# A change to a kernel

A Trainium2 kernel in raw Bass. Each change is traced through the code before it is run; then its result is given, and at the end why.

## The inputs

From the reference program:

~~~python
kernel_name = 'mk_gnn_preln_d1_gnn_r8_a548f8'
~~~

The reference program's inputs, by name, type and shape:

~~~text
x: float32 [6250, 256]
src: int32 [206250]
dst: int32 [206250]
edge_attr_32: float32 [206250, 32]
L0_gnn_W_n2m: float32 [128, 256]
L0_gnn_W_r2m: float32 [128, 32]
L0_gnn_Wl: float32 [128, 128]
L0_gnn_bl: float32 [128]
L0_gnn_Wr: float32 [128, 128]
L0_gnn_br: float32 [128]
L0_gnn_We: float32 [128, 128]
L0_gnn_att: float32 [8, 16]
L0_gnn_bias: float32 [128]
L0_gnn_W_m2n: float32 [256, 128]
~~~

## The kernel

This version passes the check below. Parts that the changes do not touch are left out, as marked.

~~~python
from contextlib import ExitStack
import numpy as np
import concourse.bass as bass
from concourse import mybir
FP32, BF16, I32 = mybir.dt.float32, mybir.dt.bfloat16, mybir.dt.int32
ALU, ACT, AX = mybir.AluOpType, mybir.ActivationFunctionType, mybir.AxisListType
P = 128
N, D_NODE, D_MSG, D_RBF, HEADS = 6250, 256, 128, 32, 8
D_HEAD = D_MSG // HEADS
E = 206250
TILES = 4
GROUP = TILES * P
GROUPS = -(-E // GROUP)
OVERLAP = GROUPS * GROUP - E
WINDOWS = -(-N // P)
LAST_ROWS = N - (WINDOWS - 1) * P
STEPS = GROUPS + WINDOWS - 1
CHUNKS = -(-GROUPS // P)
ROW = D_MSG + HEADS
PARTS = 3
HC = D_HEAD + 1
MSG = HEADS * HC
CNT = MSG + 1
AGG = CNT + D_RBF
MAXIMA = TILES * HEADS
FILLED = 72
BIG = 2.0 ** 100
NO_NODE = 1 << 20
EPS = 1e-5
SLOPE = 0.2
RING = 8
UNROLL = 16
META = 3 * TILES
XCHUNKS = 6
WRING = 4
FB = 7
FBATCH = WINDOWS // FB
assert FB * FBATCH == WINDOWS
def sweep(eng, start, lo, hi, end, ring, unroll):
    rounds = (hi - lo) // unroll
    for k in range(start, lo):
        yield k, k % ring, k // ring
    with eng.Fori(0, rounds) as b:
        for i in range(lo, lo + unroll):
            yield b * unroll + i, i % ring, b * (unroll // ring) + i // ring
    for k in range(lo + rounds * unroll, end):
        yield k, k % ring, k // ring
def inside(j, count):
    return not isinstance(j, int) or 0 <= j < count
def one(k):
    return slice(k, k + 1) if isinstance(k, int) else bass.DynSlice(k, 1)
def parts_of(parts, w, i):
    return parts[:, one(w), i].rearrange("p a d -> p (a d)")
def settled(eng, value):
    return value if isinstance(value, int) else eng.snap(eng.to_reg(value))
def high(words):
    return words.bitcast(BF16).rearrange("p (c two) -> p c two", two=2)[:, :, 1]
def at(tile, w):
    if isinstance(w, int):
        return tile[:, w]
    return tile[:, bass.DynSlice(w, 1), :].rearrange("p a d -> p (a d)")
def gat_kernel(nc, x, src, dst, edge_attr, W_n2m, W_r2m, Wl, bl, Wr, br, We, att, bias, W_m2n, out):
    xl_table = nc.dram_tensor("xl_table", (WINDOWS * P, ROW), FP32, kind="Internal").ap()
    both_table = nc.dram_tensor("both_table", (WINDOWS * P, ROW), FP32, kind="Internal").ap()
    meta_dram = nc.dram_tensor("meta_dram", (GROUPS, P, META), I32, kind="Internal").ap()
    starts_dram = nc.dram_tensor("starts_dram", (GROUPS, TILES, P), FP32, kind="Internal").ap()
    with ExitStack() as ctx:
        def sb(name, shape, dt=FP32):
            return ctx.enter_context(nc.sbuf_tensor(name, shape, dt))
        xr_parts = sb("xr_parts", [P, WINDOWS, PARTS, ROW], BF16)
        ident = sb("ident", [P, P])
        ident16 = sb("ident16", [P, P], BF16)
        iota_n = sb("iota_n", [P, P])
        att_relu = sb("att_relu", [P, D_MSG])
        Wc_diag = sb("Wc_diag", [P, TILES * ROW])
        W_outT = sb("W_outT", [P, D_NODE])
        bias_col = sb("bias_col", [P, 1])
        base_tab = sb("base_tab", [P, STEPS])
        win_tab = sb("win_tab", [1, STEPS], I32)
        grp_tab = sb("grp_tab", [1, STEPS], I32)
        edge_tab = sb("edge_tab", [1, STEPS], I32)
        banks = ctx.enter_context(nc.psum_tensor("banks", [P, 8, 512], FP32))
        prologue(nc, banks, xl_table, meta_dram, starts_dram,
                 (x, src, dst, W_n2m, W_r2m, Wl, bl, Wr, br, We, att, bias, W_m2n),
                 both_table, xr_parts, ident, ident16, iota_n, att_relu, Wc_diag, W_outT, bias_col,
                 base_tab, win_tab, grp_tab, edge_tab)
        acc = sb("acc", [P, WINDOWS, AGG])
        node_max = sb("node_max", [P, WINDOWS, HEADS])
        edge_loop(nc, banks, xl_table, meta_dram, starts_dram, edge_attr,
                  xr_parts, ident, ident16, iota_n, att_relu, Wc_diag, base_tab, win_tab, grp_tab, edge_tab,
                  acc, node_max)
        finale(nc, banks, x, xl_table, both_table, ident, att_relu, Wc_diag, W_outT, bias_col,
               acc, node_max, out)
def prologue(nc, banks, xl_table, meta_dram, starts_dram, inputs,
# ... lines 95 to 97 left out
    full_w = WINDOWS - 1
    xc = full_w // XCHUNKS
    full_g = GROUPS - 1
    with ExitStack() as ctx:
        def sb(name, shape, dt=FP32):
            return ctx.enter_context(nc.sbuf_tensor(name, shape, dt))
        def sem(name):
            return ctx.enter_context(nc.semaphore(name))
# ... lines 106 to 148 left out
        hT = sb("hT", [P, 2, D_NODE])
        x_in = [sem(f"x_in{i}") for i in range(XCHUNKS + 1)]
        flags_out = [sem(f"flags_out{i}") for i in (0, 1)]
        lr_out = [sem(f"lr_out{i}") for i in range(WRING)]
# ... lines 153 to 174 left out
        def _(sp):
            xw = x[0:full_w * P, :].rearrange("(w p) d -> p w d", p=P)
            for c in range(XCHUNKS):
                sp.dma_start(x_sb[:, c * xc:(c + 1) * xc, :], xw[:, c * xc:(c + 1) * xc, :]).then_inc(x_in[c], 16)
            sp.wait_ge(x_tail_zero, 1)
            sp.dma_start(x_sb[0:LAST_ROWS, full_w, :], x[full_w * P:N, :]).then_inc(x_in[XCHUNKS], 16)
            for c in range(CHUNKS):
                r = min(P, GROUPS - c * P)
                sp.wait_ge(flags_ready, c + 1)
                sp.dma_start(meta_dram[c * P:c * P + r], meta_b[0:r, c % 2]).then_inc(flags_out[c % 2], 16)
                sp.dma_start(starts_dram[c * P:c * P + r], starts_b[0:r, c % 2]).then_inc(flags_out[c % 2], 16)
            for w, s, _ in sweep(sp, 0, WRING, WINDOWS, WINDOWS, WRING, WRING):
                sp.wait_ge(lr_ready, w + 1)
                sp.dma_start(xl_table[bass.DynSlice(w * P, P), :], lr_sb[:, s, 0:ROW]).then_inc(lr_out[s], 16)
                sp.wait_ge(both_ready, w + 1)
                sp.dma_start(both_table[bass.DynSlice(w * P, P), :], both[:, s]).then_inc(lr_out[s], 16)
            for i in (0, 1):
                sp.wait_ge(flags_out[i], 32 * (CHUNKS // 2))
            for s in range(WRING):
                sp.wait_ge(lr_out[s], 32 * (-(-(WINDOWS - s) // WRING)))
        @block.gpsimd
        def _(pool):
            nc.gpsimd.memset(ones[:], 1.0).then_inc(ones_ready, 1)
            nc.gpsimd.memset(ident[:], 0.0).then_inc(ident_zero, 1)
            nc.gpsimd.memset(x_sb[:, full_w, :], 0.0).then_inc(x_tail_zero, 1)
            nc.gpsimd.memset(masked[:], NO_NODE).then_inc(mask_ready, 1)
            nc.gpsimd.iota(iota_ni[:], pattern=[[1, P]], base=0, channel_multiplier=0).then_inc(iotas_int, 1)
            nc.gpsimd.iota(iota_si[:], pattern=[[1, STEPS]], base=0, channel_multiplier=0).then_inc(iotas_int, 1)
            nc.gpsimd.iota(iota_wi[:], pattern=[[0, 1]], base=0, channel_multiplier=1).then_inc(iotas_int, 1)
            pool.wait_ge(ident_zero, 1)
            nc.gpsimd.affine_select(out=ident[:], in_=ident[:], compare_op=ALU.not_equal, fill=1.0, base=0,
                                    pattern=[[-1, P]], channel_multiplier=1).then_inc(ident_ready, 1)
            nc.gpsimd.memset(Wc_diag[:], 0.0).then_inc(diag_zero, 1)
            pool.wait_ge(ident_ready, 1)
            nc.gpsimd.tensor_copy(ident16[:], ident[:]).then_inc(ident16_ready, 1)
            for w, s, r in sweep(pool, 0, WRING, WINDOWS, WINDOWS, WRING, WRING):
                pool.wait_ge(lr_ready, w + 1)
                if inside(w - WRING, WINDOWS):
                    pool.wait_ge(lr_out[s], r * 32)
                nc.gpsimd.tensor_tensor(both[:, s], lr_sb[:, s, 0:ROW], lr_sb[:, s, ROW:], ALU.add
                                        ).then_inc(both_ready, 1)
        @block.scalar
        def _(act):
            for c in range(CHUNKS):
                r = min(P, full_g - c * P)
                for to, of in ((src_i, src), (dst_i, dst)):
                    act.dma_start(to[0:r, c], of[c * P * GROUP:(c * P + r) * GROUP].rearrange("(g k) -> g k", k=GROUP)
                                  ).then_inc(groups_in, 16)
            tail = full_g - (CHUNKS - 1) * P
            act.dma_start(src_i[tail:tail + 1, CHUNKS - 1], src[E - GROUP:E].rearrange("(a k) -> a k", a=1)
                          ).then_inc(groups_in, 16)
            act.dma_start(dst_i[tail:tail + 1, CHUNKS - 1, OVERLAP:], dst[E - GROUP + OVERLAP:E].rearrange(
                "(a k) -> a k", a=1)).then_inc(groups_in, 16)
            act.wait_ge(mask_ready, 1)
            act.dma_start(dst_i[tail:tail + 1, CHUNKS - 1, 0:OVERLAP], masked[:]).then_inc(groups_in, 16)
            act.dma_start(lasts_i[0:1, 0:full_g], dst[0:full_g * GROUP].rearrange("(g k) -> k g", k=GROUP)[
                GROUP - 1:GROUP, :], allow_slow_non_contiguous=True).then_inc(lasts_in, 16)
            act.dma_start(lasts_i[0:1, full_g:GROUPS], dst[E - 1:E].rearrange("(a k) -> a k", a=1)
                          ).then_inc(lasts_in, 16)
            act.dma_start(W1[:], W_n2m).then_inc(weights_in, 16)
            for i, w in enumerate((Wl, Wr, We)):
                act.dma_start(Wlre[:, i], w).then_inc(weights_in, 16)
            for t in range(TILES):
                act.dma_start(Wr2m[:, t], W_r2m).then_inc(weights_in, 16)
            act.dma_start(Wout[:], W_m2n.rearrange("(c p) m -> p c m", p=P)).then_inc(weights_in, 16)
            act.dma_start(lr_row[0:1, 0:D_MSG], bl.rearrange("(a k) -> a k", a=1)).then_inc(weights_in, 16)
            act.dma_start(lr_row[0:1, D_MSG:], br.rearrange("(a k) -> a k", a=1)).then_inc(weights_in, 16)
            act.dma_start(att_row[0:1, :].rearrange("a (h d) -> a h d", h=HEADS),
                          att.rearrange("(a h) d -> a h d", a=1)).then_inc(weights_in, 16)
            act.dma_start(bias_col[:], bias.rearrange("(p a) -> p a", a=1)).then_inc(weights_in, 16)
            act.wait_ge(var_done, 1)
            nc.scalar.activation(std[:], var_eps[:], ACT.Sqrt).then_inc(std_done, 1)
            act.wait_ge(shift_done, 1)
            for w, s, _ in sweep(act, -2, WRING, WINDOWS - 2, WINDOWS + 2, WRING, WRING):
                if inside(w + 2, WINDOWS):
                    if inside(w, WINDOWS):
                        act.wait_ge(hT_done, w + 1)
                    nc.scalar.activation(h[:, s % 2], at(x_sb, w + 2), ACT.Relu, bias=shift[:, one(w + 2)],
                                         scale=rstd[:, one(w + 2)]).then_inc(h_ready, 1)
                if inside(w - 1, WINDOWS):
                    act.wait_ge(lr_ready, w)
                    nc.scalar.activation(parts_of(xr_parts, w - 1, 0), lr_sb[:, (s - 1) % WRING, ROW:], ACT.Copy
                                         ).then_inc(hi_ready, 1)
                if inside(w - 2, WINDOWS):
                    act.wait_ge(rest_ready, w - 1)
                    nc.scalar.activation(parts_of(xr_parts, w - 2, 1), rest[:, (s - 2) % WRING], ACT.Copy
                                         ).then_inc(mid_ready, 1)
        @block.tensor
        def _(pe):
            pe.wait_ge(ident_ready, 1)
            pe.wait_ge(weights_in, 16 * n_weights)
            pe.wait_ge(ones_ready, 1)
            for i in range(3):
                nc.tensor.transpose(wps[0][:, i * P:(i + 1) * P], Wlre[:, i], ident[:]).then_inc(wT_done, 1)
            for i in range(2):
                nc.tensor.transpose(wps[1][:, i * P:(i + 1) * P], Wout[:, i], ident[:]).then_inc(wT_done, 1)
            pe.wait_ge(lasts_ready, 1)
            nc.tensor.matmul(cps[0:WINDOWS, 0:GROUPS], ones[0:1, 0:WINDOWS], lasts[:], start=True, stop=True
                             ).then_inc(lasts_spread, 1)
            pe.wait_ge(wT_ready, 2)
            for c in range(2):
                for i in range(2):
                    nc.tensor.matmul(wps[0][:, (2 * c + i) * P:(2 * c + i + 1) * P], W1[:, c * P:(c + 1) * P],
                                     WlreT[:, i], start=True, stop=True).then_inc(w_prod, 1)
            nc.tensor.matmul(wps[1][:, 0:D_MSG], Wr2m[:].rearrange("p t k -> p (t k)"), WlreT[:, 2],
                             start=True, stop=True).then_inc(w_prod, 1)
            nc.tensor.matmul(wps[1][:, D_MSG:2 * D_MSG], ones[0:1, :], att_row[:], start=True, stop=True
                             ).then_inc(w_prod, 1)
            pe.wait_ge(begun_ready, 1)
            nc.tensor.matmul(cps[:, 0:STEPS], ones[0:WINDOWS, :], begun[:], start=True, stop=True
                             ).then_inc(walk_spread, 1)
            pe.wait_ge(w_share, 1)
            w_of = Wall[:].rearrange("p b r -> p (b r)")
            nc.tensor.matmul(wps[1][:, 0:2 * ROW], ones[0:1, :], w_of[0:1, 4 * ROW:6 * ROW], start=True, stop=True
                             ).then_inc(bias_spread, 1)
            for w, s, _ in sweep(pe, -1, WRING, WINDOWS - 2, WINDOWS, WRING, WRING):
                if inside(w + 1, WINDOWS):
                    n = (s + 1) % 2
                    pe.wait_ge(h_ready, w + 2)
                    if inside(w - 1, WINDOWS):
                        pe.wait_ge(hT_ready, w)
                    nc.tensor.transpose(hT_ps[n][:, 0:P], h[:, n, 0:P], ident[:])
                    nc.tensor.transpose(hT_ps[n][:, P:2 * P], h[:, n, P:2 * P], ident[:]).then_inc(hT_done, 1)
                if inside(w, WINDOWS):
                    pe.wait_ge(hT_ready, w + 1)
                    if inside(w - 2, WINDOWS):
                        pe.wait_ge(lr_ready, w - 1)
                    lr = proj_ps[s % 2][:, 0:2 * ROW]
                    nc.tensor.matmul(lr, hT[:, s % 2, 0:P], w_of[:, 0:2 * ROW], start=True, stop=False)
                    nc.tensor.matmul(lr, hT[:, s % 2, P:2 * P], w_of[:, 2 * ROW:4 * ROW], start=False, stop=True
                                     ).then_inc(proj_done, 1)
        @block.vector
        def _(dve):
            def stats(windows):
                for w in windows:
                    if w % xc == 0:
                        dve.wait_ge(x_in[w // xc], 16)
                    nc.vector.bn_stats(bn[:, w], x_sb[:, w]).then_inc(bn_done, 1)
                    if w:
                        dve.wait_ge(bn_done, w)
                        nc.vector.bn_aggr(mv[:, w - 1], bn[:, w - 1]).then_inc(mv_done, 1)
            dve.wait_ge(iotas_int, 3)
            nc.vector.tensor_copy(iota_n[:], iota_ni[:]).then_inc(iotas_ready, 1)
            nc.vector.tensor_copy(iota_s[:], iota_si[:]).then_inc(iotas_ready, 1)
            nc.vector.tensor_copy(iota_w[:], iota_wi[:]).then_inc(iotas_ready, 1)
            dve.wait_ge(iotas_ready, 3)
            nc.vector.tensor_scalar(bound_w[:], iota_w[:], float(P), None, ALU.mult).then_inc(iotas_ready, 1)
            stats(range(2 * xc))
            dve.wait_ge(groups_in, 16 * (2 * CHUNKS + 3))
            for c in range(CHUNKS):
                r = min(P, GROUPS - c * P)
                m = meta_b[0:r, c % 2]
                if c >= 2:
                    dve.wait_ge(flags_out[c % 2], 32 * (c // 2))
                d = m[:, :, TILES:2 * TILES].bitcast(FP32)
                e = m[:, :, 2 * TILES:META].bitcast(FP32)
                nc.vector.tensor_copy(m[:, :, 0:TILES], src_i[0:r, c].rearrange("g (p t) -> g p t", t=TILES)
                                      ).then_inc(meta_ready, 1)
                nc.vector.tensor_copy(d, dst_i[0:r, c].rearrange("g (p t) -> g p t", t=TILES)).then_inc(meta_ready, 1)
                nc.vector.memset(e[:, P - 1, :], BIG).then_inc(meta_ready, 1)
                nc.vector.memset(starts_b[0:r, c % 2, :, 0], 0.0).then_inc(meta_ready, 1)
                dve.wait_ge(meta_ready, 4 * c + 4)
                nc.vector.tensor_tensor(e[:, 0:P - 1, :], d[:, 1:P, :], d[:, 0:P - 1, :], ALU.not_equal
                                        ).then_inc(runs_ready, 1)
                dve.wait_ge(runs_ready, c + 1)
                nc.vector.tensor_scalar(starts_b[0:r, c % 2, :, 1:P].rearrange("g t p -> g p t"), e[:, 0:P - 1, :],
                                        -BIG, None, ALU.mult).then_inc(starts_ready, 1)
                dve.wait_ge(starts_ready, c + 1)
                nc.vector.tensor_scalar(e[:, 0:P - 1, :], e[:, 0:P - 1, :], BIG, None, ALU.mult).then_inc(flags_ready, 1)
            dve.wait_ge(lasts_in, 32)
            nc.vector.tensor_copy(lasts[:], lasts_i[:]).then_inc(lasts_ready, 1)
            dve.wait_ge(wT_done, 5)
            nc.vector.tensor_copy(WlreT[:].rearrange("p i d -> p (i d)"), wps[0][:, 0:3 * P]).then_inc(wT_ready, 1)
            nc.vector.tensor_copy(W_outT[:], wps[1][:, 0:2 * P]).then_inc(wT_ready, 1)
            stats(range(2 * xc, WINDOWS))
            dve.wait_ge(bn_done, WINDOWS)
            nc.vector.bn_aggr(mv[:, WINDOWS - 1], bn[:, WINDOWS - 1]).then_inc(mv_done, 1)
            dve.wait_ge(mv_done, WINDOWS)
            nc.vector.tensor_scalar(var_eps[:], mv[:, :, 1], EPS, None, ALU.add).then_inc(var_done, 1)
            dve.wait_ge(std_done, 1)
            nc.vector.reciprocal(rstd[:], std[:]).then_inc(rstd_done, 1)
            dve.wait_ge(rstd_done, 1)
            nc.vector.scalar_tensor_tensor(out=shift[:], in0=mv[:, :, 0], scalar=-1.0, in1=rstd[:],
                                           op0=ALU.mult, op1=ALU.mult).then_inc(shift_done, 1)
            dve.wait_ge(lasts_spread, 1)
            dve.wait_ge(iotas_ready, 4)
            nc.vector.tensor_scalar(below[:], cps[0:WINDOWS, 0:GROUPS], bound_w[0:WINDOWS], None, ALU.is_lt
                                    ).then_inc(counted, 1)
            dve.wait_ge(counted, 1)
            nc.vector.reduce_sum(count[:], below[:], AX.X).then_inc(counted, 1)
            dve.wait_ge(counted, 2)
            nc.vector.tensor_scalar(first[:], count[:], float(GROUPS - 1), None, ALU.min).then_inc(clipped, 1)
            dve.wait_ge(clipped, 1)
            nc.vector.tensor_tensor(first_step[:], first[:], iota_w[0:WINDOWS], ALU.add).then_inc(first_ready, 1)
            dve.wait_ge(first_ready, 1)
            nc.vector.tensor_scalar(begun[:], iota_s[:], first_step[:], None, ALU.is_ge).then_inc(begun_ready, 1)
            dve.wait_ge(w_prod, 6)
            dve.wait_ge(diag_zero, 1)
            nc.vector.memset(Wall[:, 4:6], 0.0).then_inc(w_copied, 1)
            nc.vector.tensor_copy(Wall[:, 0:4, 0:D_MSG], wps[0][:, 0:4 * P].rearrange("p (b d) -> p b d", b=4)
                                  ).then_inc(w_copied, 1)
            nc.vector.tensor_copy(Wall[:, 6, 0:D_MSG], wps[1][:, 0:D_MSG]).then_inc(w_copied, 1)
            nc.vector.tensor_copy(att_bc[:], wps[1][:, D_MSG:2 * D_MSG]).then_inc(w_copied, 1)
            nc.vector.tensor_scalar(att_relu[:], wps[1][:, D_MSG:2 * D_MSG], 1.0 - SLOPE, None, ALU.mult
                                    ).then_inc(w_copied, 1)
            dve.wait_ge(w_copied, 5)
            nc.vector.tensor_copy(Wall[0:1, 4:6, 0:D_MSG], lr_row[:].rearrange("p (b d) -> p b d", b=2)
                                  ).then_inc(w_copied, 1)
            dve.wait_ge(w_copied, 6)
            nc.vector.tensor_tensor(Watt[:], Wall[:, :, 0:D_MSG], att_bc[:].unsqueeze(1).broadcast_to([P, 7, D_MSG]),
                                    ALU.mult).then_inc(w_att, 1)
            dve.wait_ge(w_att, 1)
            nc.vector.tensor_reduce(Wshare[:], Watt[:].rearrange("p b (h d) -> p b h d", h=HEADS), AX.X, ALU.add
                                    ).then_inc(w_sum, 1)
            dve.wait_ge(w_sum, 1)
            nc.vector.tensor_scalar(Wall[:, :, D_MSG:ROW], Wshare[:], SLOPE, None, ALU.mult).then_inc(w_share, 1)
            dve.wait_ge(w_share, 1)
            for t in range(TILES):
                q = slice(t * D_RBF, (t + 1) * D_RBF)
                nc.vector.tensor_copy(Wc_diag[q, t * ROW:(t + 1) * ROW], Wall[q, 6]).then_inc(w_ready, 1)
            dve.wait_ge(walk_spread, 1)
            nc.vector.tensor_scalar(base_tab[:], cps[:, 0:STEPS], -1.0, float(P), ALU.add, ALU.mult).then_inc(tabs_ready, 1)
            nc.vector.tensor_scalar(walk[0:1, 0], cps[0:1, 0:STEPS], -1.0, None, ALU.add).then_inc(walk_done, 1)
            dve.wait_ge(walk_done, 1)
            nc.vector.tensor_copy(win_tab[:], walk[0:1, 0]).then_inc(tabs_ready, 1)
            nc.vector.tensor_tensor(walk[0:1, 1], iota_s[0:1, :], walk[0:1, 0], ALU.subtract).then_inc(grp_done, 1)
            dve.wait_ge(grp_done, 1)
            nc.vector.tensor_copy(grp_tab[:], walk[0:1, 1]).then_inc(tabs_ready, 1)
            nc.vector.tensor_scalar(edge_tab[:], walk[0:1, 1], float(GROUP), float(E - GROUP), ALU.mult, ALU.min
                                    ).then_inc(tabs_ready, 1)
            dve.wait_ge(bias_spread, 1)
            nc.vector.tensor_copy(lr_bias[:], wps[1][:, 0:2 * ROW]).then_inc(bias_ready, 1)
            dve.wait_ge(bias_ready, 1)
            for w, s, r in sweep(dve, -1, WRING, WINDOWS - 2, WINDOWS + 2, WRING, WRING):
                if inside(w + 1, WINDOWS):
                    dve.wait_ge(hT_done, w + 2)
                    if inside(w - 1, WINDOWS):
                        dve.wait_ge(proj_done, w)
                    nc.vector.tensor_copy(hT[:, (s + 1) % 2], hT_ps[(s + 1) % 2][:, 0:2 * P]).then_inc(hT_ready, 1)
                if inside(w, WINDOWS):
                    dve.wait_ge(proj_done, w + 1)
                    if inside(w - WRING, WINDOWS):
                        dve.wait_ge(lr_out[s], r * 32)
                        dve.wait_ge(hi_ready, w - WRING + 1)
                    nc.vector.tensor_tensor(lr_sb[:, s], proj_ps[s % 2][:, 0:2 * ROW], lr_bias[:], ALU.add
                                            ).then_inc(lr_ready, 1)
                if inside(w - 1, WINDOWS):
                    dve.wait_ge(hi_ready, w)
                    nc.vector.tensor_tensor(rest[:, (s - 1) % WRING], lr_sb[:, (s - 1) % WRING, ROW:],
                                            parts_of(xr_parts, w - 1, 0), ALU.subtract).then_inc(rest_ready, 1)
                if inside(w - 2, WINDOWS):
                    dve.wait_ge(mid_ready, w - 1)
                    nc.vector.tensor_tensor(parts_of(xr_parts, w - 2, 2), rest[:, (s - 2) % WRING],
                                            parts_of(xr_parts, w - 2, 1), ALU.subtract).then_inc(lo_ready, 1)
def edge_loop(nc, banks, xl_table, meta_dram, starts_dram, edge_attr,
              xr_parts, ident, ident16, iota_n, att_relu, Wc_diag, base_tab, win_tab, grp_tab, edge_tab,
              acc, node_max):
    with ExitStack() as ctx:
        def sb(name, shape, dt=FP32):
            return ctx.enter_context(nc.sbuf_tensor(name, shape, dt))
        def sem(name):
            return ctx.enter_context(nc.semaphore(name))
        meta = sb("meta", [P, RING, META], I32)
        rbf = sb("rbf", [P, RING, TILES * D_RBF])
        starts = sb("starts", [MAXIMA, RING, P])
        xl_g = sb("xl_g", [P, RING, TILES, ROW])
        minus_slot = sb("minus_slot", [P, TILES])
        distance = sb("distance", [P, TILES, P])
        onehot = sb("onehot", [P, RING, TILES, P])
        onehotT = sb("onehotT", [P, 4, GROUP], BF16)
        rbfT = sb("rbfT", [P, 2, P])
        z = sb("z", [P, 2, TILES, ROW])
        u_att = sb("u_att", [P, TILES, D_MSG])
        u_sum = sb("u_sum", [P, TILES, HEADS])
        logit_all = sb("logit_all", [P, 2, FILLED])
        logit = [logit_all[:, i, 0:MAXIMA].rearrange("p (t h) -> p t h", h=HEADS) for i in (0, 1)]
        run_all = sb("run_all", [FILLED, P])
        run_max = run_all[0:MAXIMA, :]
        last_max = sb("last_max", [P, TILES, HEADS])
        last_lo = sb("last_lo", [P, TILES, HEADS], BF16)
        minus_big = sb("minus_big", [P, MAXIMA], BF16)
        plus_big = sb("plus_big", [P, MAXIMA], BF16)
        step_max = sb("step_max", [P, HEADS])
        new_max = sb("new_max", [P, HEADS])
        max_lo = sb("max_lo", [P, HEADS], BF16)
        fall = sb("fall", [P, 2, HEADS])
        shrink = sb("shrink", [P, 2, HEADS])
        above = sb("above", [P, TILES, HEADS])
        msg = sb("msg", [P, 2, TILES, AGG])
        z_ps = banks[:, 0:2].rearrange("p b (t d) -> p (b t) d", t=2)
        ohT_ps = banks[:, 2, 0:GROUP // 2].bitcast(BF16)
        rbfT_ps = banks[:, 2, GROUP // 2:GROUP // 2 + P]
        LT_all, LT_ps = banks[0:FILLED, 3, 0:P], banks[0:MAXIMA, 3, 0:P]
        FT_all, FT_ps = banks[:, 4, 0:FILLED], banks[:, 4, 0:MAXIMA].rearrange("p (t h) -> p t h", h=HEADS)
        ext_all, ext_ps = banks[:, 5, 0:MAXIMA], banks[:, 5, 0:MAXIMA].rearrange("p (t h) -> p t h", h=HEADS)
        M_all, M_ps = banks[:, 6, 0:MAXIMA], banks[:, 6, 0:MAXIMA].rearrange("p (t h) -> p t h", h=HEADS)
        U_ps = banks[:, 7, 0:AGG]
        loads = [sem(f"loads{i}") for i in range(RING)]
        gathers = [sem(f"gathers{i}") for i in range(RING)]
        FULL, GATHERED = 3 * 16, TILES * 16
        state_ready, ones_set = sem("state_ready"), sem("ones_set")
        (slot_ready, dist_ready, oh_ready, ohT_done, ohT_ready, rbfT_ready, z_done, z_ready, att_done, sum_done,
         logit_ready, LT_done, scan_done, FT_done, last_ready, last_lo_ready, ext_done, step_done, max_ready,
         fall_ready, max_kept, max_lo_ready, M_done, above_ready, weight_ready, shrink_ready,
         attr_ready, msg_ready, agg_done, scaled, added) = map(sem, (
             "slot_ready", "dist_ready", "oh_ready", "ohT_done", "ohT_ready", "rbfT_ready", "z_done", "z_ready",
             "att_done", "sum_done", "logit_ready", "LT_done", "scan_done", "FT_done", "last_ready", "last_lo_ready",
             "ext_done", "step_done", "max_ready", "fall_ready", "max_kept", "max_lo_ready", "M_done", "above_ready",
             "weight_ready", "shrink_ready", "attr_ready", "msg_ready", "agg_done", "scaled", "added"))
        block = ctx.enter_context(nc.Block())
        first, last_turn = -3, STEPS + 3
        looped = (RING - 3, STEPS - 3)
        @block.sync
        def _(sp):
            for k, s, _ in sweep(sp, 0, RING, STEPS, STEPS, RING, UNROLL):
                if inside(k - RING, STEPS):
                    sp.wait_ge(agg_done, k - RING + 1)
                g = sp.value_load(grp_tab[0:1, one(k)], min_val=0, max_val=GROUPS - 1)
                e = sp.value_load(edge_tab[0:1, one(k)], min_val=0, max_val=E - GROUP)
                sp.dma_start(meta[:, s], meta_dram[bass.DynSlice(g, 1)].rearrange("g p m -> p (g m)")
                             ).then_inc(loads[s], 16)
                sp.dma_start(rbf[:, s], edge_attr[bass.DynSlice(e, GROUP), :].rearrange("(p t) k -> p (t k)", t=TILES)
                             ).then_inc(loads[s], 16)
                row = starts_dram[bass.DynSlice(g, 1)].rearrange("g t p -> t g p")
                sp.dma_start(starts[:, s], row.broadcast_to([TILES, HEADS, P])).then_inc(loads[s], 16)
        @block.gpsimd
        def _(pool):
            nc.gpsimd.memset(logit_all[:], 1.0).then_inc(state_ready, 1)
            nc.gpsimd.memset(run_all[:], 0.0).then_inc(state_ready, 1)
            nc.gpsimd.memset(minus_big[:], -BIG).then_inc(state_ready, 1)
            nc.gpsimd.memset(plus_big[:], BIG).then_inc(state_ready, 1)
            for k, s, r in sweep(pool, 0, RING, STEPS, STEPS, RING, UNROLL):
                full = settled(pool, (r + 1) * FULL)
                pool.wait_ge(state_ready, 4)
                pool.wait_ge(loads[s], full)
                for t in range(TILES):
                    pool.indirect_dma_start(out=xl_g[:, s, t], out_offset=None, in_=xl_table,
                                            in_offset=bass.IndirectOffsetOnAxis(ap=meta[:, s, t:t + 1], axis=0)
                                            ).then_inc(gathers[s], 16)
        @block.tensor
        def _(pe):
            for k, s, r in sweep(pe, first, *looped, last_turn, RING, UNROLL):
                if inside(k + 2, STEPS):
                    pe.wait_ge(oh_ready, k + 3)
                    if inside(k + 1, STEPS):
                        pe.wait_ge(rbfT_ready, k + 2)
                    for t in range(TILES):
                        nc.tensor.transpose(ohT_ps[:, t * P:(t + 1) * P], high(onehot[:, (s + 2) % RING, t]), ident16[:])
                    nc.tensor.transpose(rbfT_ps, rbf[:, (s + 2) % RING], ident[:]).then_inc(ohT_done, 1)
                if inside(k - 3, STEPS):
                    pe.wait_ge(msg_ready, k - 2)
                    pe.wait_ge(attr_ready, k - 2)
                    if inside(k - 4, STEPS):
                        pe.wait_ge(added, k - 3)
                    for t in range(TILES):
                        mm = nc.tensor.matmul(U_ps, onehot[:, (s - 3) % RING, t], msg[:, (s - 3) % 2, t],
                                              start=t == 0, stop=t == TILES - 1)
                    mm.then_inc(agg_done, 1)
                if inside(k - 1, STEPS):
                    pe.wait_ge(scan_done, k)
                    nc.tensor.transpose(FT_all, run_all[:], ident[0:FILLED, 0:FILLED]).then_inc(FT_done, 1)
                if inside(k - 2, STEPS):
                    pe.wait_ge(max_lo_ready, k - 1)
                    nc.tensor.matmul(M_all, ident16[:], plus_big[:], start=True, stop=False)
                    for t in range(TILES):
                        to_edges = onehotT[:, (s - 2) % 4, t * P:(t + 1) * P]
                        nc.tensor.matmul(M_ps[:, t], to_edges, minus_big[:, 0:HEADS], start=False, stop=False)
                        nc.tensor.matmul(M_ps[:, t], to_edges, high(new_max[:]), start=False, stop=False)
                        mm = nc.tensor.matmul(M_ps[:, t], to_edges, max_lo[:], start=False, stop=t == TILES - 1)
                    mm.then_inc(M_done, 1)
                if inside(k + 1, STEPS):
                    pe.wait_ge(rbfT_ready, k + 2)
                    if inside(k, STEPS):
                        pe.wait_ge(z_ready, k + 1)
                    for t in range(0, TILES, 2):
                        nc.tensor.matmul(z_ps[:, t:t + 2, 0:ROW], rbfT[:, (s + 1) % 2],
                                         Wc_diag[:, t * ROW:(t + 2) * ROW], start=True, stop=False)
                if inside(k + 1, STEPS):
                    w = pe.value_load(win_tab[0:1, one(k + 1)], min_val=0, max_val=WINDOWS - 1)
                if inside(k - 1, STEPS):
                    pe.wait_ge(last_lo_ready, k)
                    nc.tensor.matmul(ext_all, ident16[:], minus_big[:], start=True, stop=False)
                    for t in range(TILES):
                        to_nodes = high(onehot[:, (s - 1) % RING, t])
                        flag = high(meta[:, (s - 1) % RING, 2 * TILES + t:2 * TILES + t + 1])
                        nc.tensor.matmul(ext_ps[:, t], to_nodes, flag.broadcast_to([P, HEADS]), start=False, stop=False)
                        nc.tensor.matmul(ext_ps[:, t], to_nodes, high(last_max[:, t]), start=False, stop=False)
                        mm = nc.tensor.matmul(ext_ps[:, t], to_nodes, last_lo[:, t], start=False, stop=t == TILES - 1)
                    mm.then_inc(ext_done, 1)
                if inside(k + 1, STEPS):
                    pe.wait_ge(ohT_ready, k + 2)
                for half in (0, 1):
                    if inside(k + 1, STEPS):
                        for t in (2 * half, 2 * half + 1):
                            for part in range(PARTS):
                                mm = nc.tensor.matmul(z_ps[:, t, 0:ROW], onehotT[:, (s + 1) % 4, t * P:(t + 1) * P],
                                                      parts_of(xr_parts, w, part),
                                                      start=False, stop=t % 2 == 1 and part == PARTS - 1)
                    if half == 0 and inside(k, STEPS):
                        full = settled(pe, k + 1)
                        pe.wait_ge(state_ready, 4)
                        pe.wait_ge(logit_ready, full)
                        nc.tensor.transpose(LT_all, logit_all[:, s % 2], ident[:]).then_inc(LT_done, 1)
                if inside(k + 1, STEPS):
                    mm.then_inc(z_done, 1)
        @block.scalar
        def _(act):
            for k, s, r in sweep(act, first, *looped, last_turn, RING, UNROLL):
                if inside(k + 3, STEPS):
                    s3, r3 = (s + 3) % RING, r + (s + 3) // RING
                    act.wait_ge(loads[s3], (r3 + 1) * FULL)
                    nc.scalar.activation(minus_slot[:], meta[:, s3, TILES:2 * TILES].bitcast(FP32), ACT.Identity,
                                         scale=-1.0, bias=base_tab[:, one(k + 3)]).then_inc(slot_ready, 1)
                if inside(k - 2, STEPS):
                    if inside(k - 4, STEPS):
                        act.wait_ge(agg_done, k - 3)
                    nc.scalar.activation(msg[:, s % 2, :, CNT:AGG],
                                         rbf[:, (s - 2) % RING].rearrange("p (t k) -> p t k", t=TILES), ACT.Copy
                                         ).then_inc(attr_ready, 1)
                if inside(k + 3, STEPS):
                    act.wait_ge(slot_ready, k + 4)
                    for t in range(TILES):
                        nc.scalar.activation(distance[:, t], iota_n[:], ACT.Abs, bias=minus_slot[:, t:t + 1]
                                             ).then_inc(dist_ready, 1)
                if inside(k - 2, STEPS):
                    act.wait_ge(fall_ready, k - 1)
                    nc.scalar.activation(shrink[:, s % 2], fall[:, s % 2], ACT.Exp).then_inc(shrink_ready, 1)
                if inside(k + 3, STEPS):
                    act.wait_ge(dist_ready, (k + 4) * TILES)
                    nc.scalar.activation(onehot[:, (s + 3) % RING], distance[:], ACT.Relu, scale=-1.0, bias=1.0
                                         ).then_inc(oh_ready, 1)
                if inside(k - 2, STEPS):
                    act.wait_ge(above_ready, k - 1)
                    nc.scalar.activation(msg[:, s % 2, :, 0:MSG].rearrange("p t (h c) -> p t h c", c=HC)[:, :, :, D_HEAD],
                                         above[:], ACT.Exp).then_inc(weight_ready, 1)
                if inside(k + 2, STEPS):
                    act.wait_ge(ohT_done, k + 3)
                    nc.scalar.activation(onehotT[:, (s + 2) % 4], ohT_ps, ACT.Copy).then_inc(ohT_ready, 1)
                    nc.scalar.activation(rbfT[:, s % 2], rbfT_ps, ACT.Copy).then_inc(rbfT_ready, 1)
        @block.vector
        def _(dve):
            nc.vector.memset(acc[:], 0.0).then_inc(scaled, 1)
            nc.vector.memset(node_max[:], -BIG).then_inc(max_kept, 1)
            nc.vector.memset(msg[:, :, :, MSG:CNT], 1.0).then_inc(ones_set, 1)
            dve.wait_ge(state_ready, 4)
            dve.wait_ge(ones_set, 1)
            window, written_out = {}, True
            for k, s, r in sweep(dve, first, *looped, last_turn, RING, UNROLL):
                for back in (3, 2) if isinstance(k, int) != written_out else ():
# ... lines 624 to 626 left out
                if inside(k, STEPS):
                    dve.wait_ge(z_done, k + 1)
                    dve.wait_ge(gathers[s], (r + 1) * GATHERED)
                    nc.vector.tensor_tensor(z[:, s % 2], z_ps[:, :, 0:ROW], xl_g[:, s], ALU.add).then_inc(z_ready, 1)
                if inside(k - 2, STEPS):
                    dve.wait_ge(max_ready, k - 1)
# ... lines 633 to 641 left out
                if inside(k - 2, STEPS):
                    dve.wait_ge(fall_ready, k - 1)
                    nc.vector.tensor_scalar(at(node_max, w_max), new_max[:], 1.0, None, ALU.mult).then_inc(max_kept, 1)
                if inside(k, STEPS):
                    dve.wait_ge(z_ready, k + 1)
# ... lines 647 to 649 left out
                if inside(k - 1, STEPS):
                    dve.wait_ge(FT_done, k)
                    flags = meta[:, (s - 1) % RING, 2 * TILES:META].bitcast(FP32)
                    nc.vector.scalar_tensor_tensor(out=last_max[:], in0=flags.unsqueeze(2).broadcast_to([P, TILES, HEADS]),
                                                   scalar=1.0 / BIG, in1=FT_ps, op0=ALU.mult, op1=ALU.mult
# ... lines 655 to 689 left out
                if inside(k - 2, STEPS):
                    dve.wait_ge(weight_ready, k - 1)
                    m = msg[:, s % 2, :, 0:MSG].rearrange("p t (h c) -> p t h c", c=HC)
                    nc.vector.tensor_tensor(m[:, :, :, 0:D_HEAD],
                                            xl_g[:, (s - 2) % RING, :, 0:D_MSG].rearrange("p t (h d) -> p t h d", d=D_HEAD),
                                            m[:, :, :, D_HEAD:HC].broadcast_to([P, TILES, HEADS, D_HEAD]), ALU.mult
                                            ).then_inc(msg_ready, 1)
# ... lines 697 to 699 left out
def finale(nc, banks, x, xl_table, both_table, ident, att_relu, Wc_diag, W_outT, bias_col, acc, node_max, out):
    with ExitStack() as ctx:
        def sb(name, shape, dt=FP32):
            return ctx.enter_context(nc.sbuf_tensor(name, shape, dt))
        def sem(name):
            return ctx.enter_context(nc.semaphore(name))
# ... lines 706 to 743 left out
        def span(tile, b):
            return tile[:, bass.DynSlice(b * FB, FB)]
        @block.sync
        def _(sp):
            def rows(table, b, n=FB):
                return table[bass.DynSlice(b * (FB * P), n * P), :].rearrange("(w p) d -> p w d", p=P)
            def load_both(b):
                sp.dma_start(both_in[:, b % 2], rows(both_table, b)).then_inc(both_loaded[b % 2], 16)
            def load_xl(b):
                sp.dma_start(xl_in[:, b % 2], rows(xl_table, b)).then_inc(xl_loaded[b % 2], 16)
            def load_x(b, n=FB):
                sp.dma_start(x_in[:, b % 2, 0:n], rows(x, b, n)).then_inc(x_loaded[b % 2], 16)
            for b in (0, 1):
                load_both(b)
                load_xl(b)
                load_x(b)
            for b in range(FBATCH):
                if b + 2 < FBATCH:
                    sp.wait_ge(z_added, b + 1)
                    load_both(b + 2)
                    sp.wait_ge(own_done, b + 1)
                    load_xl(b + 2)
                sp.wait_ge(result_ready, 2 * (b + 1))
                whole = FB if b < FBATCH - 1 else FB - 1
                sp.dma_start(rows(out, b, whole), result[:, b % 2, 0:whole]).then_inc(written[b % 2], 16)
                if b + 2 < FBATCH - 1:
                    load_x(b + 2)
                elif b + 2 == FBATCH - 1:
                    sp.wait_ge(tail_zero, 1)
                    load_x(b + 2, FB - 1)
                    sp.dma_start(x_in[0:LAST_ROWS, b % 2, FB - 1], x[N - LAST_ROWS:N, :]).then_inc(tail_loaded, 16)
            sp.dma_start(out[N - LAST_ROWS:N, :], result[0:LAST_ROWS, (FBATCH - 1) % 2, FB - 1]
                         ).then_inc(written[(FBATCH - 1) % 2], 16)
            for i in (0, 1):
                sp.wait_ge(written[i], 16 * (len(range(i, FBATCH, 2)) + (i == (FBATCH - 1) % 2)))
        @block.gpsimd
        def _(pool):
            for b, s, r in sweep(pool, 0, *turns[1:]):
                if isinstance(b, int) and b == FBATCH - 2:
                    pool.wait_ge(result_ready, 2 * b)
                    nc.gpsimd.memset(x_in[:, (FBATCH - 1) % 2, FB - 1], 0.0).then_inc(tail_zero, 1)
                pool.wait_ge(x_loaded[s], (r + 1) * 16)
                if isinstance(b, int) and b == FBATCH - 1:
                    pool.wait_ge(tail_loaded, 16)
                for half, (lo, hi) in enumerate(halves):
                    pool.wait_ge(y_copied, b * 2 + half + 1)
                    nc.gpsimd.tensor_tensor(result[:, s, lo:hi], result[:, s, lo:hi], x_in[:, s, lo:hi], ALU.add
                                            ).then_inc(result_ready, 1)
        @block.tensor
        def _(pe):
            for b, s, r in sweep(pe, *turns):
                n = b + 1
                if inside(n, FBATCH):
                    pe.wait_ge(mean_done, n + 1)
                    if inside(b - 1, FBATCH):
                        pe.wait_ge(gatT_ready, b)
                    for i in range(FB):
                        mm = nc.tensor.transpose(T_ps[0:D_RBF, i], mean[:, i], ident[:])
                    mm.then_inc(meanT_done, 1)
                    if inside(b, FBATCH):
                        pe.wait_ge(z_added, n)
                    pe.wait_ge(meanT_ready, n + 1)
                    for i in range(FB):
                        mm = nc.tensor.matmul(z_ps[:, i, 0:ROW], meanT[:, i], Wc_diag[0:D_RBF, 0:ROW],
                                              start=True, stop=True)
                    mm.then_inc(z_done, 1)
                if inside(b, FBATCH):
                    pe.wait_ge(gat_done, b + 1)
                    for i in range(FB):
                        mm = nc.tensor.transpose(T_ps[:, i], gat[:, i], ident[:])
                    mm.then_inc(gatT_done, 1)
                    pe.wait_ge(gatT_ready, b + 1)
                    for half, (lo, hi) in enumerate(halves):
                        if half or inside(b - 1, FBATCH):
                            pe.wait_ge(y_copied, b * 2 + half)
                        for i in range(lo, hi):
                            mm = nc.tensor.matmul(y_ps[:, i - lo], gatT[:, i], W_outT[:], start=True, stop=True)
                        mm.then_inc(y_done, 1)
        @block.scalar
        def _(act):
            for b, s, r in sweep(act, *turns):
                n = b + 1
                if inside(n, FBATCH):
                    act.wait_ge(meanT_done, n + 1)
                    nc.scalar.activation(meanT[:], T_ps[0:D_RBF, 0:FB], ACT.Copy).then_inc(meanT_ready, 1)
                if inside(b, FBATCH):
                    act.wait_ge(gatT_done, b + 1)
                    nc.scalar.activation(gatT[:], T_ps[:, 0:FB], ACT.Identity, bias=bias_col[:]).then_inc(gatT_ready, 1)
                if inside(n, FBATCH):
                    act.wait_ge(falls_done, n * 2 + 2)
                    nc.scalar.activation(weights[:], falls[:], ACT.Exp).then_inc(weights_done, 1)
                if inside(b, FBATCH):
                    if inside(b - 2, FBATCH):
                        act.wait_ge(written[s], r * 16)
                    for half, (lo, hi) in enumerate(halves):
                        act.wait_ge(y_done, b * 2 + half + 1)
                        nc.scalar.activation(result[:, s, lo:hi], y_ps[:, 0:hi - lo], ACT.Copy
                                             ).then_inc(y_copied, 1)
        @block.vector
        def _(dve):
            def heads(ap):
                return ap.rearrange("p w (h d) -> p w h d", h=HEADS)
            def spread(ap):
                return ap.unsqueeze(3).broadcast_to([P, FB, HEADS, D_HEAD])
            for b, s, r in sweep(dve, *turns):
                n, n_s = b + 1, (s + 1) % 2
                n_r = r + (s + 1) // 2
                if inside(n, FBATCH):
                    a = span(acc, n)
                    if inside(b, FBATCH):
                        dve.wait_ge(meanT_done, n)
                    nc.vector.tensor_scalar(deg[:], a[:, :, MSG], 1.0, None, ALU.max).then_inc(deg_done, 1)
                    dve.wait_ge(deg_done, n + 1)
                    nc.vector.reciprocal(inv_deg[:], deg[:]).then_inc(inv_done, 1)
# ... lines 858 to 903 left out
_INS = ["x", "src", "dst", "edge_attr_32"] + ["L0_gnn_" + n for n in (
    "W_n2m", "W_r2m", "Wl", "bl", "Wr", "br", "We", "att", "bias", "W_m2n")]
def kernel(**inputs):
    import concourse.bacc as bacc
    from concourse.bass_utils import run_bass_kernel_spmd as run
    nc = bacc.Bacc("TRN2", target_bir_lowering=False, num_devices=1)
    arrays, args = {}, []
    for name in _INS:
        a = np.ascontiguousarray(inputs[name])
        arrays[f"in_{name}"] = a
        args.append(nc.dram_tensor(f"in_{name}", a.shape, mybir.dt.from_np(a.dtype), kind="ExternalInput").ap())
    args.append(nc.dram_tensor("out_0", (N, D_NODE), FP32, kind="ExternalOutput").ap())
    gat_kernel(nc, *args)
    return run(nc, [arrays], core_ids=[0]).results[0]["out_0"]
~~~

## The check

Each version is built for the chip and then run in the instruction-level simulator with its race detector on. The run must end, and the outputs must be finite and agree with the reference within bounds. A version can fail by a data race, a semaphore race, a deadlock, NaN or inf, wrong values, a read of memory that it has not written, or a refusal by the build. The simulator fills memory that was never written with NaN and refuses most reads of bytes that still belong to an earlier tile.

## Change 1, to the kernel above

~~~diff
--- before.py
+++ after.py
@@ -471,7 +471,7 @@
         U_ps = banks[:, 7, 0:AGG]
         loads = [sem(f"loads{i}") for i in range(RING)]
         gathers = [sem(f"gathers{i}") for i in range(RING)]
-        FULL, GATHERED = 3 * 16, TILES * 16
+        FULL, GATHERED = 3 * 16, 16
         state_ready, ones_set = sem("state_ready"), sem("ones_set")
         (slot_ready, dist_ready, oh_ready, ohT_done, ohT_ready, rbfT_ready, z_done, z_ready, att_done, sum_done,
          logit_ready, LT_done, scan_done, FT_done, last_ready, last_lo_ready, ext_done, step_done, max_ready,
@@ -507,10 +507,9 @@
                 full = settled(pool, (r + 1) * FULL)
                 pool.wait_ge(state_ready, 4)
                 pool.wait_ge(loads[s], full)
-                for t in range(TILES):
-                    pool.indirect_dma_start(out=xl_g[:, s, t], out_offset=None, in_=xl_table,
-                                            in_offset=bass.IndirectOffsetOnAxis(ap=meta[:, s, t:t + 1], axis=0)
-                                            ).then_inc(gathers[s], 16)
+                pool.indirect_dma_start(out=xl_g[:, s], out_offset=None, in_=xl_table,
+                                        in_offset=bass.IndirectOffsetOnAxis(ap=meta[:, s, 0:TILES], axis=0)
+                                        ).then_inc(gathers[s], 16)
         @block.tensor
         def _(pe):
             for k, s, r in sweep(pe, first, *looped, last_turn, RING, UNROLL):
~~~

### Trace

1. Hunks in order.
- Hunk 1: `FULL, GATHERED = 3 * 16, 16`. `GATHERED` falls from 64 to 16; `FULL` stays 48. It touches the wait on `gathers[s]`.
- Hunk 2: four indirect DMAs per step, each with an index column `meta[:, s, t:t + 1]` of shape [128, 1] and destination `xl_g[:, s, t]` of shape [128, 136], become one. The new one has index `meta[:, s, 0:TILES]`, [128, 4], and destination `xl_g[:, s]`, [128, 4, 136].

2. Does the semaphore count still match? The printed wait is `dve.wait_ge(gathers[s], (r + 1) * GATHERED)`. At k=0, s=0, r=0 the wait is for 16, and one DMA adds 16. At k=8, s=0, r=1 the wait is for 32, with two DMAs on the slot. In the loop, `sweep` yields r = b*2 + i//8, so k=24 has s=0, r=3, target 64, four DMAs. The last step has STEPS = 403 + 49 - 1 = 451, so k=450 has s=2, r=56, target 912 and 57 DMAs. The counts agree.

3. Can two DMAs in flight on one slot mix their increments? The refill at k waits for `agg_done >= k - RING + 1` on SP before the three loads, and Pool waits for those loads at `(r + 1) * FULL`. `agg_done` for k-8 follows `msg_ready`, which follows the DVE read of that slot after its gather wait. The earlier gather has therefore reached its full 16 before the next is issued. The Trainium skill asks for one semaphore per slot in flight, and `gathers` has eight.

4. Is the reuse of bytes ordered? `xl_g[:, s]` covers exactly the four former destinations. Its last reader is the multiply on `xl_g[:, (s - 2) % RING, :, 0:D_MSG]`, which increments `msg_ready`; PE waits on that before `agg_done`. The `agg_done` wait on SP, followed by the load wait on Pool, covers both `meta` and `xl_g`.

5. Are there enough indices, and are they written? `meta` holds 12 int32 words per slot: words 0 to 3 are sources, 4 to 7 destinations, 8 to 11 flags. The prologue writes `m[:, :, 0:TILES]` from `src_i` as integers, and the load fills `meta[:, s]`. The slice 0:4 names sources only. The sources lie in 0..6249 and the table has 49*128 = 6272 rows, so no individual index leaves the table.

6. How are addresses formed? Formerly partition p had one index and one 136-word run (544 bytes) in each DMA. The four sources of partition p are edges 4p to 4p+3 of the group; nothing in the code makes them consecutive node numbers. The new destination has strides ROW then 1, so its partition row is one contiguous run of 4*136 = 544 words, 2176 bytes. The operation must apply a fresh index after every 136 words, in the order t=0..3 within p.

7. What if only one offset per partition is applied? For sources 10, 700, 33 and 5000, the run would start at row 10 and continue through rows 11, 12 and 13. Tile 0 would be right and tiles 1 to 3 would hold other nodes' rows. With the largest source, 6249, the run ends at row 6252, below 6272, so it stays inside the table, which the prologue fills entirely: `x_sb`'s tail is zeroed and all 49 windows are stored. The result would be finite. `z`, the logits and the messages would all use wrong rows, three quarters of the edges.

8. Which reading holds? The Trainium skill says that one descriptor moves one contiguous run of the last dim, and lists indirect copies on GpSimd, but it does not say how a [128, 4] index block pairs with a [128, 4, 136] destination. No printed line settles it. The passing form keeps one index per partition, although `meta` and `xl_g` already store the four side by side, and this is the only unresolved place.

9. Is there a limit on descriptors? The new DMA gathers 512 rows of 544 bytes at most, the same total as before, and 65,535 per engine concerns SP and ACT. The destination indices are not scattered, so the unique-index rule does not apply.

10. Weighing: semaphores, slots and bounds close in steps 2 to 5. The remaining risk is the four-column index. The likelier forecast is that one offset per partition governs the contiguous 544-word run, giving finite but wrong rows for t=1..3. If each of the 512 indices is honoured in order, the version passes, with `dve.wait_ge(gathers[s], (r + 1) * GATHERED)` closing the access.

Verdict before the run: it gives wrong values (chance of passing: 42 in 100).

### Result

The version was refused by the build.

~~~text
AssertionError: indirect_dma_start: index AP has shape (128, 4); DMA_INDIRECT1D only supports one index per partition (free dims must be 1). Use a [P, 1] index and gather/scatter along the partition dim instead.
  line 915, in kernel: gat_kernel(nc, *args)
  line 89, in gat_kernel: edge_loop(nc, banks, xl_table, meta_dram, starts_dram, edge_attr,
  line 500, in edge_loop: @block.gpsimd
  line 510, in _: pool.indirect_dma_start(out=xl_g[:, s], out_offset=None, in_=xl_table,
~~~

## Why change 1 failed

Another version passed the same check. Against the failing version:

~~~diff
--- before.py
+++ after.py
@@ -305,6 +305,7 @@
                                      ).then_inc(proj_done, 1)
         @block.vector
         def _(dve):
+            early = (XCHUNKS - 1) * xc
             def stats(windows):
                 for w in windows:
                     if w % xc == 0:
@@ -319,7 +320,7 @@
             nc.vector.tensor_copy(iota_w[:], iota_wi[:]).then_inc(iotas_ready, 1)
             dve.wait_ge(iotas_ready, 3)
             nc.vector.tensor_scalar(bound_w[:], iota_w[:], float(P), None, ALU.mult).then_inc(iotas_ready, 1)
-            stats(range(2 * xc))
+            stats(range(early))
             dve.wait_ge(groups_in, 16 * (2 * CHUNKS + 3))
             for c in range(CHUNKS):
                 r = min(P, GROUPS - c * P)
@@ -346,7 +347,7 @@
             dve.wait_ge(wT_done, 5)
             nc.vector.tensor_copy(WlreT[:].rearrange("p i d -> p (i d)"), wps[0][:, 0:3 * P]).then_inc(wT_ready, 1)
             nc.vector.tensor_copy(W_outT[:], wps[1][:, 0:2 * P]).then_inc(wT_ready, 1)
-            stats(range(2 * xc, WINDOWS))
+            stats(range(early, WINDOWS))
             dve.wait_ge(bn_done, WINDOWS)
             nc.vector.bn_aggr(mv[:, WINDOWS - 1], bn[:, WINDOWS - 1]).then_inc(mv_done, 1)
             dve.wait_ge(mv_done, WINDOWS)
@@ -471,7 +472,7 @@
         U_ps = banks[:, 7, 0:AGG]
         loads = [sem(f"loads{i}") for i in range(RING)]
         gathers = [sem(f"gathers{i}") for i in range(RING)]
-        FULL, GATHERED = 3 * 16, 16
+        FULL, GATHERED = 3 * 16, TILES * 16
         state_ready, ones_set = sem("state_ready"), sem("ones_set")
         (slot_ready, dist_ready, oh_ready, ohT_done, ohT_ready, rbfT_ready, z_done, z_ready, att_done, sum_done,
          logit_ready, LT_done, scan_done, FT_done, last_ready, last_lo_ready, ext_done, step_done, max_ready,
@@ -507,9 +508,10 @@
                 full = settled(pool, (r + 1) * FULL)
                 pool.wait_ge(state_ready, 4)
                 pool.wait_ge(loads[s], full)
-                pool.indirect_dma_start(out=xl_g[:, s], out_offset=None, in_=xl_table,
-                                        in_offset=bass.IndirectOffsetOnAxis(ap=meta[:, s, 0:TILES], axis=0)
-                                        ).then_inc(gathers[s], 16)
+                for t in range(TILES):
+                    pool.indirect_dma_start(out=xl_g[:, s, t], out_offset=None, in_=xl_table,
+                                            in_offset=bass.IndirectOffsetOnAxis(ap=meta[:, s, t:t + 1], axis=0)
+                                            ).then_inc(gathers[s], 16)
         @block.tensor
         def _(pe):
             for k, s, r in sweep(pe, first, *looped, last_turn, RING, UNROLL):
~~~

The build stops in `pool.indirect_dma_start(out=xl_g[:, s], ...)`. Its index `ap=meta[:, s, 0:TILES]` takes all 128 partitions of `meta`, one ring slot and words 0 to 3, so its shape is (128, 4). The message states the deciding rule: DMA_INDIRECT1D supports one index per partition, and the free dims of the index AP must be 1. Here the free dim is `TILES` = 4. Nothing printed before the result states this rule. The assertion is raised while the Pool block is being traced, at the call itself, so no semaphore count or source value plays any part.

In the repair, hunks 1 to 3 only move the split between the two `stats` calls from window 16 to window 40 and do not touch the gather. Hunk 5 removes the fault. It restores `for t in range(TILES)` with `meta[:, s, t:t + 1]`, shape (128, 1), and destination `xl_g[:, s, t]`. That meets the rule rather than silencing the check. Hunk 4 goes with it: four DMAs of 16 bring `gathers[s]` to 64 per use, so `GATHERED` must be `TILES * 16` again. Left at 16, the DVE wait could be met before all four gathers had landed (not run).

On a chip. The build refuses this version, so no program exists and nothing reaches a chip.

The trace in hindsight. Step 8 went wrong. It left open "how a [128, 4] index block pairs with a [128, 4, 136] destination" and treated the question as one of addressing only. Steps 7 and 10 then offered two outcomes, wrong rows or a pass. Whether the builder accepts such an index was never asked, so the refusal received no weight. Both outcomes assumed without checking that the call would build.

The sign was in the printed code: four separate calls, each with `meta[:, s, t:t + 1]`, although the four sources and the four destination tiles already lie side by side. Step 8 noticed this and drew no conclusion about operand legality.

The counts in step 2 hold on a recount: 403 groups, 451 steps, target 912 for k=450. The wrong-row arithmetic of step 7 describes a program that was never built (not run).

To carry over. When several indirect DMAs are merged into one, check the shape of the index AP first: this builder takes one index per partition, [P, 1], and refuses a [P, 4] block even where the semaphore counts and bytes agree.
